# Output sum of the recurrence split into two channel halves, the second half moved one step later on the Vector queue

A Trainium2 kernel in raw Bass, reviewed for correctness before it was run.

## The reference

~~~python
import numpy as np
import jax
import jax.numpy as jnp
def _softmax(x, axis=-1):
    return jax.nn.softmax(x, axis=axis)
def _gelu(x):
    return jax.nn.gelu(x, approximate=True)
def _silu(x):
    return jax.nn.silu(x)
def _sigmoid(x):
    return jax.nn.sigmoid(x)
def _layernorm(x, axis=-1, eps=1e-05):
    m = jnp.mean(x, axis=axis, keepdims=True)
    v = jnp.var(x, axis=axis, keepdims=True)
    return (x - m) / jnp.sqrt(v + eps)
def _scatter_add(tgt, idx, src, axis=0):
    return tgt.at[idx].add(src)
def _segment_sum(src, seg, n):
    return jax.ops.segment_sum(src, seg, n)
kernel_name = 'mk_cond_resid_d2_seqx_r2_79a8fd'
def setup_inputs(seed: int=0):
    np.random.seed(seed)
    _w = jnp.asarray
    def _rec_inputs():
        import jax
        import jax.numpy as jnp
        _rk = jax.random.key(seed)
        x = -0.000125 + 0.9999 * jax.random.normal(jax.random.fold_in(_rk, 1), (32, 512, 512), jnp.float32)
        _lenS = 512 - jax.random.randint(jax.random.fold_in(_rk, 7), (32,), 0, max(1, 512 // 4) + 1, jnp.int32)
        _lenS2 = 512 - jax.random.randint(jax.random.fold_in(_rk, 8), (32,), 0, max(1, 512 // 4) + 1, jnp.int32)
        cond_1024 = 0.00513981 + 1.0024 * jax.random.normal(jax.random.fold_in(_rk, 11), (32, 512), jnp.float32)
        return (x, cond_1024)
    x, cond_1024 = _rec_inputs()
    def _L0_cond_setup():
        import jax, jax.numpy as jnp
        import numpy as np
        IN_FEATURES = 512
        OUT_FEATURES = 512
        BATCH = 32
        SEQ = 512
        EPS = 1e-08
        key = jax.random.key(seed)
        k1, k2, k3 = jax.random.split(key, 3)
        Efou = jax.random.normal(k1, (BATCH, SEQ, IN_FEATURES), dtype=jnp.float32)
        y = jax.random.normal(k2, (BATCH, IN_FEATURES), dtype=jnp.float32)
        weight = jax.random.normal(k3, (IN_FEATURES, OUT_FEATURES), dtype=jnp.float32)
        return {'Efou': Efou, 'y': y, 'weight': weight}
    _L0_cond_all = _L0_cond_setup()
    _L0_cond_in = {k: v for k, v in _L0_cond_all.items() if k in ('weight',)}
    del _L0_cond_all
    def _L1_cond_setup():
        import jax, jax.numpy as jnp
        import numpy as np
        import math
        N, T, D, H = (128, 256, 512, 512)
        key = jax.random.key(seed)
        k1, k2, k3, k4 = jax.random.split(key, 4)
        x = jax.random.normal(k1, (N, T, D), dtype=jnp.float32)
        h0 = jax.random.normal(k2, (N, H), dtype=jnp.float32)
        Wx = jax.random.normal(k3, (D, H), dtype=jnp.float32) / math.sqrt(D)
        Wh = jax.random.normal(k4, (H, H), dtype=jnp.float32) / math.sqrt(H)
        b = jnp.zeros((H,), dtype=jnp.float32)
        return {'x': x, 'h0': h0, 'Wx': Wx, 'Wh': Wh, 'b': b}
    _L1_cond_all = _L1_cond_setup()
    _L1_cond_in = {k: v for k, v in _L1_cond_all.items() if k in ('Wx', 'Wh', 'b')}
    del _L1_cond_all
    return {'x': x, 'cond_1024': cond_1024, 'L0_cond_weight': _L0_cond_in['weight'], 'L1_cond_Wx': _L1_cond_in['Wx'], 'L1_cond_Wh': _L1_cond_in['Wh'], 'L1_cond_b': _L1_cond_in['b']}
def reference(x, cond_1024, L0_cond_weight, L1_cond_Wx, L1_cond_Wh, L1_cond_b):
    import jax
    import jax.numpy as jnp
    def _L0_cond_ref(Efou, y, weight):
        import jax, jax.numpy as jnp
        import numpy as np
        IN_FEATURES = 512
        OUT_FEATURES = 512
        BATCH = 32
        SEQ = 512
        EPS = 1e-08
        scale = 1.0 / np.sqrt(np.float32(weight.shape[0]))
        ys = y * scale
        d = jax.lax.rsqrt(jnp.einsum('bi,io->bo', ys * ys, weight * weight) + EPS)
        out = jnp.einsum('bsi,io->bso', Efou * ys[:, None, :], weight) * d[:, None, :]
        return out
    def _L1_cond_ref(x, h0, Wx, Wh, b):
        import jax, jax.numpy as jnp
        import numpy as np
        import math
        N, T, D, H = (128, 256, 512, 512)
        xw = jnp.einsum('ntd,dh->nth', x, Wx) + b
        def step(h_prev, xw_t):
            h_next = jnp.tanh(xw_t + h_prev @ Wh)
            return (h_next, h_next)
        _, hs = jax.lax.scan(step, h0, jnp.swapaxes(xw, 0, 1))
        return jnp.swapaxes(hs, 0, 1)
    x = x + _L0_cond_ref(x, cond_1024, L0_cond_weight)
    x = x + _L1_cond_ref(x, cond_1024, L1_cond_Wx, L1_cond_Wh, L1_cond_b)
    return x
_drawn_inputs = setup_inputs
def setup_inputs(seed=0):
    import zlib
    import numpy as np
    out = dict(_drawn_inputs(seed))
    spreads = {'L1_cond_b': (0.0, 0.1)}
    factors = {}
    for name, (base, spread) in spreads.items():
        noise = np.random.default_rng([zlib.crc32(name.encode()), seed]).standard_normal(out[name].shape)
        drawn = base * np.exp(spread * noise) if base else spread * noise
        out[name] = jnp.asarray(drawn.astype(out[name].dtype))
    for name, factor in factors.items():
        out[name] = (out[name] * factor).astype(out[name].dtype)
    return out
~~~

## The kernel before

This version passed the check below.

~~~python
from contextlib import ExitStack
import concourse.bass as bass
from concourse import mybir
FP32 = mybir.dt.float32
FP32R = mybir.dt.float32r
FP16 = mybir.dt.float16
I32 = mybir.dt.int32
ALU = mybir.AluOpType
ACT = mybir.ActivationFunctionType
AX = mybir.AxisListType
P = 128
SQ = 32
EPS = 1e-8
LO = 1024.0
STEPS = 16
GROUP = 4
NG = STEPS // GROUP
STAGES = 3
def i_is(value, number):
    return isinstance(value, int) and value == number
def cond_resid_kernel(nc, x, cond, w0, wx, wh, bias, out):
    B, SEQ, F = x.shape
    FC = F // P
    NQ = P // SQ
    COLS = STEPS * B
    GCOLS = GROUP * B
    NBLK = SEQ // STEPS
    assert B == SQ and COLS == 512 and F == NQ * P and FC == NQ
    YSCALE = float(1.0 / F ** 0.5)
    HALVES = (slice(0, FC // 2), slice(FC // 2, FC))
    PAIR = 2 * GROUP
    x_blocks = x.rearrange("b (i t) (q n) -> i q b t n", t=STEPS, q=NQ)
    out_pairs = out.rearrange("b (j t) (q n) -> j q b t n", t=PAIR, q=NQ)
    with ExitStack() as ctx:
        def sb(name, shape, dt=FP32):
            return ctx.enter_context(nc.sbuf_tensor(name, shape, dt))
        def pb(name, shape=(P, 512)):
            return ctx.enter_context(nc.psum_tensor(name, list(shape), FP32))
        def sem(name):
            return ctx.enter_context(nc.semaphore(name))
        w0_raw, wx_raw, wh_raw = (sb(n, [P, FC, F]) for n in ("w0_raw", "wx_raw", "wh_raw"))
        w0_hi, w0_lo, wx_hi, wx_lo = (sb(n, [P, FC, F], FP32R) for n in ("w0_hi", "w0_lo", "wx_hi", "wx_lo"))
        wh_hi, wh_lo = (sb(n, [P, FC, F], FP16) for n in ("wh_hi", "wh_lo"))
        def raw_chunks(w, k):
            return w[:, k, :].rearrange("p (q m f) -> p m q f", q=NQ, m=FC)
        def part_chunks(w, k):
            return w[:, k, :].rearrange("p (m q f) -> p m q f", q=NQ, m=FC)
        bias_t = sb("bias_t", [P, FC])
        cond_rows = sb("cond_rows", [P, P])
        cond_t = sb("cond_t", [P, FC, B])
        ys_sq = sb("ys_sq", [P, FC, B])
        ys_cols = sb("ys_cols", [P, FC, GROUP, B])
        d_cols = sb("d_cols", [P, FC, STEPS, B])
        d_var, d_root, d_inv = (sb(n, [P, FC, B]) for n in ("d_var", "d_root", "d_inv"))
        wh_max, wh_max_all = sb("wh_max", [P, 1]), sb("wh_max_all", [P, 1])
        exps = sb("exps", [P, 3], I32)
        wh_up, wh_down, wh_down_lo = (sb(n, [P, 1]) for n in ("wh_up", "wh_down", "wh_down_lo"))
        table_warm = sb("table_warm", [P, FC])
        x_rows = sb("x_rows", [P, STEPS, FC, SQ])
        x_t = sb("x_t", [P, 2, FC, STEPS, B])
        xs = sb("xs", [P, NG, FC, GCOLS])
        xs_hi, xs_lo = (sb(n, [P, FC, COLS], FP32R) for n in ("xs_hi", "xs_lo"))
        zd = sb("zd", [P, 2, COLS])
        x1 = sb("x1", [P, 2, FC, COLS])
        x1_hi, x1_lo = (sb(n, [P, FC, COLS], FP32R) for n in ("x1_hi", "x1_lo"))
        xw = sb("xw", [P, 2, FC, COLS])
        pre_hi, pre = sb("pre_hi", [P, FC, B]), sb("pre", [P, FC, B])
        h_parts = sb("h_parts", [P, FC, 2, B], FP16)
        lo_max = sb("lo_max", [P, 2])
        y_t = sb("y_t", [P, 2, FC, GROUP, B])
        y_rows = sb("y_rows", [P, STEPS, FC, SQ])
        w_sq, wh_cols = x1[:, 0], x1[:, 1]
        rec_ps = [pb(f"rec_ps{i}", (P, FC // 2, 2, P)) for i in range(2)]
        h_ps = pb("h_ps", (P, FC, 2 * GROUP, B))
        mm_ps = [pb(f"mm_ps{i}") for i in range(4)]
        setup_ps = h_ps[:, :, 0, :]
        w0_in, wx_in, wh_in, cond_in, bias_in = (sem(n) for n in ("w0_in", "wx_in", "wh_in", "cond_in", "bias_in"))
        x_loaded = sem("x_loaded")
        stored = [sem(f"stored{k}") for k in range(2)]
        cond_ready, ys_sq_ready, w_sq_ready, d_var_ready, d_root_ready, d_ready = (
            sem(n) for n in ("cond_ready", "ys_sq_ready", "w_sq_ready", "d_var_ready", "d_root_ready", "d_ready"))
        var_done, first_done, max_ready, max_all_ready = (
            sem(n) for n in ("var_done", "first_done", "max_ready", "max_all_ready"))
        w0_hi_ready, w0_ready, wx_hi_ready, wx_ready, wh_cols_ready, wh_ready, dve_done = (
            sem(n) for n in ("w0_hi_ready", "w0_ready", "wx_hi_ready", "wx_ready", "wh_cols_ready", "wh_ready", "dve_done"))
        x_turned, xs_ready, xs_hi_ready, xs_lo_ready = (
            sem(n) for n in ("x_turned", "xs_ready", "xs_hi_ready", "xs_lo_ready"))
        z_done, zd_ready, x1_ready, x1_hi_ready, x1_lo_ready = (
            sem(n) for n in ("z_done", "zd_ready", "x1_ready", "x1_hi_ready", "x1_lo_ready"))
        xw_done, xw_ready = sem("xw_done"), sem("xw_ready")
        rec_done, pre_part, pre_ready, h_hi_ready, h_ready, h_seen, h_lo_ready = (
            [sem(f"{n}{i}") for i in range(2)] for n in ("rec_done", "pre_part", "pre_ready", "h_hi_ready", "h_ready",
                                                         "h_seen", "h_lo_ready"))
        y_ready, y_rows_ready = sem("y_ready"), sem("y_rows_ready")
        FIRST, LOOP_FROM, LOOP_TO = -2, 2, NBLK - 2
        assert LOOP_FROM % 2 == 0 and (LOOP_TO - LOOP_FROM) % 2 == 0
        def run_blocks(engine, block_body, pairs):
            for i in range(FIRST, LOOP_FROM):
                block_body(i, i >= 0, i >= -1, True, i % 2)
            if pairs:
                with engine.Fori(0, (LOOP_TO - LOOP_FROM) // 2) as j:
                    for parity in range(2):
                        block_body(j * 2 + (LOOP_FROM + parity), True, True, True, parity)
            else:
                with engine.Fori(LOOP_FROM, LOOP_TO) as i:
                    block_body(i, True, True, True, None)
            for i in range(LOOP_TO, NBLK):
                block_body(i, True, i + 1 < NBLK, i + 2 < NBLK, i % 2)
        TURN_OUT_AT = {1: 3, 7: 0, 10: 1, 13: 2}
        SCALE_OUT_AT = {2: 0, 4: 1, 6: 2, 8: 3}
        TURN_IN_AT = {3: 0, 9: 1, 11: 2, 12: 3}
        X1_HIGH_AT = {3: 0, 5: 1, 7: 2, 9: 3}
        XS_HIGH_AT = {8: 0, 11: 1, 13: 2, 14: 3}
        XW_OUT_AT = {12: 0, 13: 1, 14: 2, 15: 3}
        LAYER0_UNITS = [(m, half) for m in range(FC) for half in range(2)]
        LAYER1_UNITS = [(0, 0), (1, 0), (2, 0), (0, 1), (1, 1), (3, 0), (2, 1), (3, 1)]
        block = ctx.enter_context(nc.Block())
        @block.sync
        def _(sp):
            def quarter(q):
                return slice(q * SQ, (q + 1) * SQ)
            def load_weight(w_raw, w, loaded):
                rows = w.rearrange("(q c f) n -> q f c n", q=NQ, c=FC)
                for q in range(NQ):
                    sp.dma_start(w_raw[quarter(q)], rows[q]).then_inc(loaded, 16)
            def load(n):
                if not i_is(n, 0):
                    sp.wait_ge(x_turned, n * NG)
                for q in range(NQ):
                    sp.dma_start(x_rows[quarter(q)].rearrange("p t c f -> p t (c f)"), x_blocks[n, q]).then_inc(x_loaded, 16)
            def store(i, pair):
                sp.wait_ge(y_rows_ready, i * NG + 2 * pair + 2)
                for q in range(NQ):
                    sp.dma_start(out_pairs[i * 2 + pair, q],
                                 y_rows[quarter(q), pair * PAIR:(pair + 1) * PAIR].rearrange("p t c f -> p t (c f)")
                                 ).then_inc(stored[pair], 16)
            cond_quarters = cond.rearrange("b (q n) -> q b n", q=NQ)
            for q in range(NQ):
                sp.dma_start(cond_rows[quarter(q)], cond_quarters[q]).then_inc(cond_in, 16)
            load(0)
            load_weight(w0_raw, w0, w0_in)
            load_weight(wx_raw, wx, wx_in)
            load_weight(wh_raw, wh, wh_in)
            def block_body(i, load_next):
                if not i_is(i, 0):
                    store(i - 1, 1)
                if load_next:
                    load(i + 3)
                store(i, 0)
            load(1)
            load(2)
            for i in range(LOOP_FROM):
                block_body(i, True)
            with sp.Fori(LOOP_FROM, NBLK - STAGES) as i:
                block_body(i, True)
            for i in range(NBLK - STAGES, NBLK):
                block_body(i, False)
            store(NBLK - 1, 1)
            for pair in range(2):
                sp.wait_ge(stored[pair], NBLK * NQ * 16)
        @block.gpsimd
        def _(pool):
            g = nc.gpsimd
            def scale_in(n, grp, par):
                pool.wait_ge(x_turned, n * NG + grp + 1)
                g.tensor_tensor(xs[:, grp], x_t[:, par, :, grp * GROUP:(grp + 1) * GROUP, :].rearrange("p c t b -> p c (t b)"),
                                ys_cols[:].rearrange("p c t b -> p c (t b)"), ALU.mult).then_inc(xs_ready, 1)
            def xs_low(n, grp):
                pool.wait_ge(xs_hi_ready, n * NG + grp + 1)
                cols = slice(grp * GCOLS, (grp + 1) * GCOLS)
                g.tensor_tensor(xs_lo[:, :, cols], xs[:, grp], xs_hi[:, :, cols].bitcast(FP32),
                                ALU.subtract).then_inc(xs_lo_ready, 1)
            def x1_sum(n, m, par):
                pool.wait_ge(zd_ready, n * FC + m + 1)
                g.tensor_tensor(x1[:, par, m, :], zd[:, m % 2, :], x_t[:, par, m].rearrange("p t b -> p (t b)"),
                                ALU.add).then_inc(x1_ready, 1)
            def x1_low(n, m, par):
                pool.wait_ge(x1_hi_ready, n * FC + m + 1)
                g.tensor_tensor(x1_lo[:, m, :], x1[:, par, m, :], x1_hi[:, m, :].bitcast(FP32),
                                ALU.subtract).then_inc(x1_lo_ready, 1)
            def block_body(i, rec, prod, turn, par):
                if i_is(i, -1):
                    pool.wait_ge(wx_hi_ready, FC)
                    for k in range(FC):
                        g.tensor_tensor(part_chunks(wx_lo, k), raw_chunks(wx_raw, k),
                                        part_chunks(wx_hi, k).bitcast(FP32), ALU.subtract).then_inc(wx_ready, 1)
                    pool.wait_ge(max_ready, 1)
                    g.partition_all_reduce(wh_max_all[:], wh_max[:], P, bass.bass_isa.ReduceOp.max).then_inc(max_all_ready, 1)
                if prod:
                    x1_sum(i + 1, 0, 1 - par)
                if turn:
                    scale_in(i + 2, 0, par)
                if prod:
                    x1_low(i + 1, 0, 1 - par)
                    for m in (1, 2):
                        x1_sum(i + 1, m, 1 - par)
                        x1_low(i + 1, m, 1 - par)
                    x1_sum(i + 1, 3, 1 - par)
                    x1_low(i + 1, 3, 1 - par)
                if turn:
                    scale_in(i + 2, 1, par)
                    xs_low(i + 2, 0)
                    scale_in(i + 2, 2, par)
                    xs_low(i + 2, 1)
                    scale_in(i + 2, 3, par)
                    xs_low(i + 2, 2)
                    xs_low(i + 2, 3)
            pool.wait_ge(ys_sq_ready, 1)
            run_blocks(pool, block_body, True)
        @block.vector
        def _(dve):
            v = nc.vector
            done = [0]
            def link(ins):
                done[0] += 1
                ins.then_inc(dve_done, 1)
                dve.wait_ge(dve_done, done[0])
            v.memset(h_parts[:], 0.0).then_inc(h_hi_ready[0], 1)
            dve.wait_ge(cond_in, NQ * 16)
            v.transpose(cond_t[:], cond_rows[:].rearrange("p (c f) -> p c f", c=FC)).then_inc(cond_ready, 1)
            dve.wait_ge(cond_ready, 1)
            for t in range(GROUP):
                last = v.tensor_scalar(ys_cols[:, :, t, :], cond_t[:], YSCALE, None, ALU.mult)
            link(last)
            v.tensor_tensor(ys_sq[:], ys_cols[:, :, 0, :], ys_cols[:, :, 0, :], ALU.mult).then_inc(ys_sq_ready, 1)
            def setup_layer0():
                dve.wait_ge(w0_in, NQ * 16)
                for k in range(FC):
                    v.tensor_tensor(part_chunks(w_sq, k), raw_chunks(w0_raw, k), raw_chunks(w0_raw, k),
                                    ALU.mult).then_inc(w_sq_ready, 1)
                dve.wait_ge(w0_hi_ready, FC)
                for k in range(FC):
                    v.tensor_tensor(part_chunks(w0_lo, k), raw_chunks(w0_raw, k),
                                    part_chunks(w0_hi, k).bitcast(FP32), ALU.subtract).then_inc(w0_ready, 1)
                dve.wait_ge(var_done, 1)
                v.tensor_scalar(d_var[:], setup_ps, EPS, None, ALU.add).then_inc(d_var_ready, 1)
                dve.wait_ge(d_root_ready, 1)
                link(v.reciprocal(d_inv[:], d_root[:]))
                link(v.tensor_tensor(d_var[:], d_var[:], d_inv[:], ALU.mult))
                link(v.tensor_tensor(d_var[:], d_var[:], d_inv[:], ALU.mult))
                link(v.tensor_scalar(d_var[:], d_var[:], -0.5, 1.5, ALU.mult, ALU.add))
                link(v.tensor_tensor(d_var[:], d_var[:], d_inv[:], ALU.mult))
                for t in range(STEPS):
                    v.tensor_copy(d_cols[:, :, t, :], d_var[:]).then_inc(d_ready, 1)
                dve.wait_ge(wh_in, NQ * 16)
                v.tensor_reduce(wh_max[:], wh_raw[:].rearrange("p c n -> p (c n)"), AX.X, ALU.max,
                                apply_absolute_value=True).then_inc(max_ready, 1)
                dve.wait_ge(d_ready, STEPS)
            def setup_recurrence():
                dve.wait_ge(max_all_ready, 1)
                link(v.tensor_single_scalar(exps[:, 0:1], wh_max_all[:].bitcast(I32), 23, op=ALU.logical_shift_right))
                link(v.tensor_scalar(exps[:, 0:1], exps[:, 0:1], 32.0, None, ALU.max))
                link(v.tensor_scalar(exps[:, 1:2], exps[:, 0:1], -1.0, 268.0, ALU.mult, ALU.add))
                link(v.tensor_scalar(exps[:, 2:3], exps[:, 0:1], -14.0, None, ALU.add))
                link(v.tensor_single_scalar(wh_up[:].bitcast(I32), exps[:, 1:2], 23, op=ALU.logical_shift_left))
                link(v.tensor_single_scalar(wh_down[:].bitcast(I32), exps[:, 2:3], 23, op=ALU.logical_shift_left))
                link(v.tensor_scalar(wh_down_lo[:], wh_down[:], 1.0 / LO, None, ALU.mult))
                wh_scaled = w0_raw
                dve.wait_ge(wh_cols_ready, FC)
                link(v.tensor_scalar(wh_scaled[:], wh_cols, wh_up[:], None, ALU.mult))
                link(v.tensor_copy(wh_hi[:], wh_scaled[:]))
                link(v.tensor_tensor(wh_scaled[:], wh_scaled[:], wh_hi[:], ALU.subtract))
                v.tensor_scalar(wh_lo[:], wh_scaled[:], LO, None, ALU.mult).then_inc(wh_ready, 1)
            def turn_in(n, grp, par):
                if grp == 0:
                    dve.wait_ge(x_loaded, (n + 1) * (NQ * 16))
                v.transpose(x_t[:, par, :, grp * GROUP:(grp + 1) * GROUP, :].rearrange("p c t b -> p t c b"),
                            x_rows[:, grp * GROUP:(grp + 1) * GROUP]).then_inc(x_turned, 1)
            def scale_out(n, m):
                dve.wait_ge(z_done, n * FC + m + 1)
                if not (i_is(n, 0) and m < 2):
                    dve.wait_ge(x1_ready, n * FC + m - 1)
                v.tensor_tensor(zd[:, m % 2, :], mm_ps[m][:],
                                d_cols[:, m].rearrange("p t b -> p (t b)"), ALU.mult).then_inc(zd_ready, 1)
            def sum_out(grp, par):
                at = grp % 2 * GROUP
                v.tensor_tensor(y_t[:, grp % 2], h_ps[:, :, at:at + GROUP, :],
                                x1[:, par, :, grp * GCOLS:(grp + 1) * GCOLS].rearrange("p c (t b) -> p c t b", t=GROUP),
                                ALU.add).then_inc(y_ready, 1)
            def turn_out(i, grp):
                dve.wait_ge(y_ready, i * NG + grp + 1)
                if grp % 2 == 0 and not i_is(i, 0):
                    dve.wait_ge(stored[grp // 2], i * (NQ * 16))
                v.transpose(y_rows[:, grp * GROUP:(grp + 1) * GROUP], y_t[:, grp % 2].rearrange("p c t b -> p t c b")).then_inc(y_rows_ready, 1)
            def pre_high(n, half, s, par):
                dve.wait_ge(rec_done[half], n + 1)
                v.scalar_tensor_tensor(out=pre_hi[:, HALVES[half]], in0=rec_ps[half][:, :, 0, 0:B], scalar=wh_down[:],
                                       in1=xw[:, par, HALVES[half], s * B:(s + 1) * B], op0=ALU.mult,
                                       op1=ALU.add).then_inc(pre_part[half], 1)
            def pre_cross(n, half):
                dve.wait_ge(pre_part[half], n + 1)
                v.scalar_tensor_tensor(out=pre[:, HALVES[half]], in0=rec_ps[half][:, :, 1, 0:B], scalar=wh_down_lo[:],
                                       in1=pre_hi[:, HALVES[half]], op0=ALU.mult,
                                       op1=ALU.add).then_inc(pre_ready[half], 1)
            def h_low(n, half, s):
                dve.wait_ge(h_ready[half], n + 1).then_inc(h_seen[half], 1)
                v.tensor_tensor_reduce(out=h_parts[:, HALVES[half], 1, :],
                                       in0=h_ps[:, HALVES[half], s % (2 * GROUP), :],
                                       in1=h_parts[:, HALVES[half], 0, :], scale=LO, scalar=0.0, op0=ALU.subtract,
                                       op1=ALU.max, accum_out=lo_max[:, half:half + 1]).then_inc(h_lo_ready[half], 1)
            def block_body(i, rec, prod, turn, par):
                if i_is(i, -1):
                    setup_layer0()
                for s in range(STEPS):
                    n = i * STEPS + s
                    if rec:
                        if s == 0:
                            dve.wait_ge(xw_ready, i * FC + FC)
                        pre_high(n, 0, s, par)
                        pre_high(n, 1, s, par)
                        pre_cross(n, 0)
                        pre_cross(n, 1)
                        if s in TURN_OUT_AT and not (i_is(i, 0) and s == 1):
                            grp = TURN_OUT_AT[s]
                            turn_out(i if s > 1 else i - 1, grp)
                    if prod and s in SCALE_OUT_AT:
                        scale_out(i + 1, SCALE_OUT_AT[s])
                    if turn and s in TURN_IN_AT:
                        turn_in(i + 2, TURN_IN_AT[s], par)
                    if i_is(i, -1) and s == max(SCALE_OUT_AT):
                        setup_recurrence()
                    if rec:
                        for half in range(2):
                            h_low(n, half, s)
                        if s % GROUP == GROUP - 1:
                            sum_out(s // GROUP, par)
                if i_is(i, -1):
                    dve.wait_ge(xw_ready, FC)
                    dve.wait_ge(first_done, 1)
                    link(v.tensor_tensor(xw[:, 0, :, 0:B], setup_ps, xw[:, 0, :, 0:B], ALU.add))
            run_blocks(dve, block_body, True)
            turn_out(NBLK - 1, NG - 1)
        @block.scalar
        def _(act):
            a = nc.scalar
            def xs_high(n, grp):
                act.wait_ge(xs_ready, n * NG + grp + 1)
                if grp == 0 and not i_is(n, 0):
                    act.wait_ge(z_done, n * FC)
                a.activation(xs_hi[:, :, grp * GCOLS:(grp + 1) * GCOLS], xs[:, grp], ACT.Copy).then_inc(xs_hi_ready, 1)
            def x1_high(n, m, par):
                act.wait_ge(x1_ready, n * FC + m + 1)
                if m == 0 and not i_is(n, 0):
                    act.wait_ge(xw_done, n * FC)
                a.activation(x1_hi[:, m, :], x1[:, par, m, :], ACT.Copy).then_inc(x1_hi_ready, 1)
            def xw_out(n, m, par):
                act.wait_ge(xw_done, n * FC + m + 1)
                a.activation(xw[:, par, m, :], mm_ps[m][:], ACT.Identity, bias=bias_t[:, m:m + 1]).then_inc(xw_ready, 1)
            def step(n, s):
                for half in range(2):
                    act.wait_ge(pre_ready[half], n + 1)
                    a.activation(h_parts[:, HALVES[half], 0, :], pre[:, HALVES[half]], ACT.Tanh).then_inc(h_hi_ready[half], 1)
                for half in range(2):
                    a.activation(h_ps[:, HALVES[half], s % (2 * GROUP), :], pre[:, HALVES[half]],
                                 ACT.Tanh).then_inc(h_ready[half], 1)
            def block_body(i, rec, prod, turn, par):
                if i_is(i, -1):
                    act.wait_ge(wx_in, NQ * 16)
                    for k in range(FC):
                        a.activation(part_chunks(wx_hi, k), raw_chunks(wx_raw, k), ACT.Copy).then_inc(wx_hi_ready, 1)
                    act.wait_ge(wh_in, NQ * 16)
                    for k in range(FC):
                        a.activation(part_chunks(wh_cols, k), raw_chunks(wh_raw, k), ACT.Copy).then_inc(wh_cols_ready, 1)
                for s in range(STEPS):
                    if rec:
                        step(i * STEPS + s, s)
                    if prod:
                        if s in X1_HIGH_AT:
                            x1_high(i + 1, X1_HIGH_AT[s], 1 - par)
                    if turn and s in XS_HIGH_AT:
                        xs_high(i + 2, XS_HIGH_AT[s])
                    if prod and s in XW_OUT_AT:
                        xw_out(i + 1, XW_OUT_AT[s], 1 - par)
                if i_is(i, -2):
                    act.wait_ge(d_var_ready, 1)
                    a.activation(d_root[:], d_var[:], ACT.Sqrt).then_inc(d_root_ready, 1)
                    act.wait_ge(bias_in, NQ * 16)
                    a.activation(table_warm[:], bias_t[:], ACT.Tanh)
            with nc.allow_non_contiguous_dma(reason="512 values of the bias, once"):
                bias_quarters = bias.rearrange("(q c f) -> q f c", q=NQ, c=FC)
                for q in range(NQ):
                    act.dma_start(bias_t[q * SQ:(q + 1) * SQ], bias_quarters[q]).then_inc(bias_in, 16)
            act.wait_ge(w0_in, NQ * 16)
            for k in range(FC):
                a.activation(part_chunks(w0_hi, k), raw_chunks(w0_raw, k), ACT.Copy).then_inc(w0_hi_ready, 1)
            run_blocks(act, block_body, True)
        @block.tensor
        def _(pe):
            mm = nc.tensor.matmul
            def cols(m):
                return slice(m * P, (m + 1) * P)
            def setup_layer0():
                pe.wait_ge(ys_sq_ready, 1)
                pe.wait_ge(w_sq_ready, FC)
                for m in range(FC):
                    for k in range(FC):
                        last = mm(setup_ps[:, m, :], w_sq[:, k, cols(m)], ys_sq[:, k, :],
                                  start=(k == 0), stop=(k == FC - 1))
                last.then_inc(var_done, 1)
            def setup_recurrence():
                pe.wait_ge(wh_cols_ready, FC)
                pe.wait_ge(d_var_ready, 1)
                for m in range(FC):
                    for k in range(FC):
                        last = mm(setup_ps[:, m, :], wh_cols[:, k, cols(m)], cond_t[:, k, :],
                                  start=(k == 0), stop=(k == FC - 1))
                last.then_inc(first_done, 1)
            def product(m, half, w_h, w_l, v_h, v_l, before_chunk=None):
                for k in range(FC)[HALVES[half]]:
                    if before_chunk is not None:
                        before_chunk(k)
                    mm(mm_ps[m][:], w_l[:, k, cols(m)], v_h[:, k, :], start=(k == 0), stop=False)
                    mm(mm_ps[m][:], w_h[:, k, cols(m)], v_h[:, k, :], start=False, stop=False)
                    last = mm(mm_ps[m][:], w_h[:, k, cols(m)], v_l[:, k, :], start=False, stop=(k == FC - 1))
                return last
            def layer0_unit(n, u):
                m, half = LAYER0_UNITS[u]
                if u == 0:
                    pe.wait_ge(xs_hi_ready, n * NG + NG)
                    pe.wait_ge(xs_lo_ready, n * NG + NG)
                if half == 0 and not i_is(n, 0):
                    pe.wait_ge(xw_ready, (n - 1) * FC + m + 1)
                last = product(m, half, w0_hi, w0_lo, xs_hi, xs_lo)
                if half:
                    last.then_inc(z_done, 1)
            def layer1_unit(n, u):
                m, half = LAYER1_UNITS[u]
                def x1_chunk(k):
                    pe.wait_ge(x1_hi_ready, n * FC + k + 1)
                    pe.wait_ge(x1_lo_ready, n * FC + k + 1)
                if half == 0:
                    pe.wait_ge(zd_ready, n * FC + m + 1)
                last = product(m, half, wx_hi, wx_lo, x1_hi, x1_lo, x1_chunk if m == 0 else None)
                if half:
                    last.then_inc(xw_done, 1)
            def step(i, s):
                n = i * STEPS + s
                def cross(half, ks):
                    for m in range(FC)[HALVES[half]]:
                        for k in ks:
                            mm(rec_ps[half][:, m % 2, 1, 0:B], wh_lo[:, k, cols(m)], h_parts[:, k, 0, :],
                               start=(m % 2 == 0 and k == 0), stop=False, skip_group_check=True)
                pe.wait_ge(h_hi_ready[0], n + 1)
                cross(0, (0, 1))
                if not i_is(n, 0):
                    pe.wait_ge(pre_ready[1], n)
                cross(1, (0, 1))
                if not i_is(n, 0):
                    pe.wait_ge(h_hi_ready[1], n)
                cross(0, (2, 3))
                cross(1, (2, 3))
                for k_half in range(2):
                    if not i_is(n, 0):
                        pe.wait_ge(h_lo_ready[k_half], n)
                    for half in range(2):
                        for m in range(FC)[HALVES[half]]:
                            for k in range(FC)[HALVES[k_half]]:
                                last = mm(rec_ps[half][:, m % 2, :, 0:B], wh_hi[:, k, cols(m)], h_parts[:, k, :, :],
                                          start=False, stop=(m % 2 == 1 and k == FC - 1), skip_group_check=True)
                        if k_half:
                            last.then_inc(rec_done[half], 1)
            def block_body(i, rec, prod, turn, par):
                if i_is(i, -1):
                    setup_layer0()
                    pe.wait_ge(w0_ready, FC)
                if i_is(i, 0):
                    pe.wait_ge(wh_ready, 1)
                for s in range(STEPS):
                    if rec:
                        step(i, s)
                    if i_is(i, -1) and s == STEPS // 2:
                        setup_recurrence()
                        pe.wait_ge(wx_ready, FC)
                    if prod and s < STEPS // 2:
                        layer0_unit(i + 1, s)
                    if prod and s >= STEPS // 2:
                        layer1_unit(i + 1, s - STEPS // 2)
            run_blocks(pe, block_body, False)
_INS = ["x", "cond_1024", "L0_cond_weight", "L1_cond_Wx", "L1_cond_Wh", "L1_cond_b"]
def kernel(**inputs):
    import numpy as np
    import concourse.bacc as bacc
    from concourse.bass_utils import run_bass_kernel_spmd
    nc = bacc.Bacc("TRN2", target_bir_lowering=False, num_devices=1)
    arrays, args = {}, []
    for name in _INS:
        a = np.ascontiguousarray(inputs[name])
        arrays[f"in_{name}_dram"] = a
        args.append(nc.dram_tensor(f"in_{name}_dram", a.shape, mybir.dt.from_np(a.dtype), kind="ExternalInput").ap())
    shape = inputs["x"].shape
    out = nc.dram_tensor("out_dram", shape, FP32, kind="ExternalOutput").ap()
    cond_resid_kernel(nc, *args, out)
    r = run_bass_kernel_spmd(nc, [arrays], core_ids=[0])
    return r.results[0]["out_dram"]
~~~

## The change

The residual sum `h_ps + x1` for each group of four time steps used to be one Vector instruction over all four feature chunks, issued at the group's last step. It now becomes two shorter instructions, one per half of the chunks. The first stays at the group's last step and the second goes into the first step of the next group, so that less Vector work sits on the recurrence's critical path at any one step. The `y_ready` counts double to match, and a trailing call handles the last group of the last block.

~~~diff
--- before.py
+++ after.py
@@ -271,15 +271,15 @@
                 if not (i_is(n, 0) and m < 2):
                     dve.wait_ge(x1_ready, n * FC + m - 1)
                 v.tensor_tensor(zd[:, m % 2, :], mm_ps[m][:],
                                 d_cols[:, m].rearrange("p t b -> p (t b)"), ALU.mult).then_inc(zd_ready, 1)
-            def sum_out(grp, par):
-                at = grp % 2 * GROUP
-                v.tensor_tensor(y_t[:, grp % 2], h_ps[:, :, at:at + GROUP, :],
-                                x1[:, par, :, grp * GCOLS:(grp + 1) * GCOLS].rearrange("p c (t b) -> p c t b", t=GROUP),
+            def sum_out(grp, half, par):
+                c, at = HALVES[half], grp % 2 * GROUP
+                v.tensor_tensor(y_t[:, grp % 2, c], h_ps[:, c, at:at + GROUP, :],
+                                x1[:, par, c, grp * GCOLS:(grp + 1) * GCOLS].rearrange("p c (t b) -> p c t b", t=GROUP),
                                 ALU.add).then_inc(y_ready, 1)
             def turn_out(i, grp):
-                dve.wait_ge(y_ready, i * NG + grp + 1)
+                dve.wait_ge(y_ready, (i * NG + grp + 1) * 2)
                 if grp % 2 == 0 and not i_is(i, 0):
                     dve.wait_ge(stored[grp // 2], i * (NQ * 16))
                 v.transpose(y_rows[:, grp * GROUP:(grp + 1) * GROUP], y_t[:, grp % 2].rearrange("p c t b -> p t c b")).then_inc(y_rows_ready, 1)
             def pre_high(n, half, s, par):
@@ -322,14 +322,17 @@
                     if rec:
                         for half in range(2):
                             h_low(n, half, s)
                         if s % GROUP == GROUP - 1:
-                            sum_out(s // GROUP, par)
+                            sum_out(s // GROUP, 0, par)
+                        if s % GROUP == 0 and not i_is(n, 0):
+                            sum_out((s // GROUP - 1) % NG, 1, par if s else 1 - par)
                 if i_is(i, -1):
                     dve.wait_ge(xw_ready, FC)
                     dve.wait_ge(first_done, 1)
                     link(v.tensor_tensor(xw[:, 0, :, 0:B], setup_ps, xw[:, 0, :, 0:B], ALU.add))
             run_blocks(dve, block_body, True)
+            sum_out(NG - 1, 1, (NBLK - 1) % 2)
             turn_out(NBLK - 1, NG - 1)
         @block.scalar
         def _(act):
             a = nc.scalar
~~~

## The check

The check is the build for the chip, then a run in the instruction-level simulator with its race detector on. The run must end, and the outputs must be finite and agree with the reference within bounds. The ways it can end:

A. it passes
B. a data race: two accesses to the same memory (SBUF, PSUM or DRAM) that nothing orders, a PSUM bank conflict among them
C. a semaphore race: a wait that different increments can meet, or an increment or clear that is not ordered with a wait and can change what the wait sees
D. deadlock or hang: instructions wait on each other for ever, whether the build finds the cycle, the simulator stops, or the run times out
E. NaN or inf turns up in an output or on the way
F. wrong values: finite, but they differ from the reference by more than the check allows
G. a read of memory that was never written or still holds another tile's data, or an access out of bounds
H. the build refuses the kernel: no space, an operand or instruction that the hardware rules do not allow, or a check of the builder such as low-precision accumulation
I. the chip stops the program with an error

## The review, before the run

**`y_ready` counts.** Only `sum_out` increments it and only `turn_out` waits on it, both on the Vector queue.
- Block 0 skips the sum at `n == 0`, so it gives 7 increments (s=3,4,7,8,11,12,15). Every later block gives 8, so block i starts at 8i-1 and reaches 8i at s=0.
- The wait is `(i * NG + grp + 1) * 2`, and `TURN_OUT_AT` places the calls before the sums of the same step.
- At s=1, group 3 of block i-1 needs 8i and has 8i.
- At s=7, group 0 needs 8i+2 and has it from s=3 and s=4.
- At s=10, group 1 needs 8i+4; s=7 and s=8 supply it.
- At s=13, group 2 needs 8i+6; s=11 and s=12 supply it.
- After the last block the count is 255. The trailing `sum_out(NG - 1, 1, ...)` makes 256, and `turn_out(NBLK - 1, NG - 1)` waits for 256.
- Every wait equals all increments issued so far, so no early pass and no hang is possible.

**`x1` across the block edge.** This place deserves the least trust. The late half of group 3 runs at s=0 of block i and reads `x1[:, 1 - par, 2:4, 384:512]`. In the same block Pool's `x1_sum(i + 1, m, 1 - par)` overwrites that parity.
- Pool first waits `pool.wait_ge(zd_ready, n * FC + m + 1)`. `scale_out(i+1, m)` raises it at s=2, 4, 6 and 8, after the s=0 sum in the Vector queue.
- `turn_out` at s=1 also waits for that sum's `y_ready`, so its completion is observed before s=2.
- The parity `par if s else 1 - par` is right: block 1 at s=0 reads parity 0, which is block 0. The final call uses 31 % 2 = 1.
- The data is present: the earlier `dve.wait_ge(xw_ready, i * FC + FC)` follows transitively from every `x1` chunk of that block.

**`h_ps` slots and banks.** The tile is 4 KiB per partition, so chunks 0–1 fill one 2 KiB bank and chunks 2–3 the next.
- The late sum follows `h_low(n, 1, s)`, which waits `h_ready[1] >= n + 1`, so Scalar's write to bank 1 for that step has finished.
- Scalar's next write there needs `pre_ready[1] >= n + 2`. That comes from `pre_cross(n+1, 1)`, later in the Vector queue than the sum.
- The early sum is guarded the same way by `pre_ready[0]`. The previous version relied on the same ordering.
- Slots: group 0 uses 0–3, the late read is at s=4, and Scalar rewrites slot 0 at s=8. Group 1 uses 4–7, read at s=8 and rewritten from s=12. Group 2 is read at s=12 and its slots are rewritten from the next s=0. Group 3 is read at the next s=0 and rewritten from s=4.
- Tensor writes `h_ps` only through `setup_ps`, before the recurrence starts.

**`y_t` reuse.** There are two slots by `grp % 2`. Slot 0 is written at s=3,4, read at s=7, written at s=11,12 and read at s=13. Slot 1 is written at s=7,8, read at s=10, written at s=15 and the next s=0, and read at s=1. Each overwrite follows its reader in the same queue by several instructions. The two halves touch disjoint bytes.

**Output path.** `y_rows_ready` and `stored` counts are unchanged, since `turn_out` runs at the same steps.

**Shapes and build.** All three operands become [128, 2, 4, 32], with one PSUM input and one SBUF input. `HALVES` slices in this position already exist in `pre_high`. The wait expression stays affine in the loop register, as others already are. `i_is(n, 0)` is true only for the literal first step.

**Numerics.** The same additions are made on the same elements.

Chances: A 94%, B 2.5%, C 0.5%, D 0.5%, E 0.2%, F 1%, G 0.4%, H 0.7%, I 0.2%.

Forecast: A

## The result

The version passed the check.

## Which parts matter

Each of these was run through the same check:

- the change without its part at lines 332 to 332 (from `turn_out(NBLK - 1, NG - 1)`) of the kernel before: deadlocked ("DeadlockException: Deadlock detected! / simulate(): machine quiescent with 6 timeline(s) still parked — deadlock: /   core 0 I-2075: parked on SemWait { wait: SyncWait { sync_type: semaphore, id: 150, ant_name: Some("y_ready"), wait_mode: sem_ge_imm, wait_value: Some(256), wait_reg: None }, receive_overhead_ns: 7 }")

## Why

The change cuts one Vector instruction into two and moves the second half across a step boundary, and once per block across a block boundary. Four things had to keep holding.

**The `y_ready` count.** Only `sum_out` raises it, and only `turn_out` waits on it.
- Block 0 skips the late sum through `not i_is(n, 0)` and gives 7 increments. Blocks 1 to 31 give 8 each. The loop total is 7 + 31 × 8 = 255.
- The last wait is `(i * NG + grp + 1) * 2` with i = 31 and grp = 3, which is 256. The added `sum_out(NG - 1, 1, (NBLK - 1) % 2)` supplies the missing one.

The run without that line decides this point. It stopped with `y_ready` parked on `wait_value: Some(256)`. In code order, all remaining `sum_out` calls come before `turn_out(NBLK - 1, NG - 1)` on the Vector queue. The final turn therefore waits for an increment that nothing later can give. The message counts 6 parked timelines and shows one. By the code, sync's `store(NBLK - 1, 1)` would be stuck behind it, since it needs `y_rows_ready` at 128.

**Where the late half sits.** Within a step `turn_out` is issued before `sum_out`, so each late sum must fall in an earlier step than its turn.
- The late sums are at s = 4, 8, 12 and the next 0. The turns, from `TURN_OUT_AT`, are at 7, 10, 13 and the next 1.
- Groups 2 and 3 have their turn in the very next step, with no step to spare. Moving either turn one step earlier would put its wait ahead of its own increment in one in-order queue, which is a hang (not run).
- Leaving the wait undoubled would let it pass early, so it would no longer cover the sum's write to `y_t` (not run).

**`x1` over the block edge.** The late sum of group 3 runs at s = 0 of block i and reads parity `1 - par`. Pool's `x1_sum(i + 1, m, 1 - par)` overwrites that parity in the same block.
- Pool first waits `pool.wait_ge(zd_ready, n * FC + m + 1)`, and `scale_out` raises it no earlier than s = 2.
- Between the two, `turn_out` at s = 1 waits for 8i, which includes the late sum's completion.
- `par if s else 1 - par` selects the old block's buffer. Plain `par` would have added the wrong block's residual (not run).

**`h_ps` slots and banks.** The late sum follows `h_low(n, 1, s)`, which waits on `h_ready[1]`, so Scalar's write of that step is finished.
- Scalar's next write to that bank needs `pre_ready[1]` from `pre_cross(n + 1, 1)`. That instruction waits on `pre_part[1]`, raised by a `pre_high` issued after the sum.
- The slots read are rewritten four steps after the late sum: read at s = 4, 8, 12, 0 and rewritten from s = 8, 12, 0, 4.

The pass, with the race detector on, agrees with all four. Only the trailing line was tested by removal. The parity choice, the first-step guard and the doubled wait rest on reading the code. Nothing shown gives timing, so whether the split shortens the critical path is open.

## On a chip

The Trainium skill ("PSUM — Partial Sum Buffer") says hardware neither arbitrates nor stalls when two engines touch the same bank and quadrant at once. The Vector and Scalar turns on `h_ps` therefore rest on the `h_ready`, `pre_part` and `pre_ready` waits in the code and on the order of the Vector queue. No chip run or timing is shown.

## The review in hindsight

The review was right, and the deciding step was the full count: 7 increments in block 0, 8 in each later block, "After the last block the count is 255", with the trailing call making 256. The run without that call stopped on exactly the wait for 256, so this count is confirmed by a run. The review also picked the block edge of `x1` as the least trusted place and closed it with the `zd_ready` wait and the parity expression; the pass agrees.

One argument is thinner than the code allows. For `y_t` the review says that "Each overwrite follows its reader in the same queue by several instructions". Distance in a queue is not an order by itself. The firmer line is `dve.wait_ge(pre_part[half], n + 1)` in `pre_cross`. At the step after a turn it waits for a `pre_high` issued behind that turn, so the in-order queue has passed the turn before the next sum into that slot is issued. The conclusion does not change.

## What to carry to other kernels

When one instruction is split and part of it moves into the next trip, count the semaphore over the whole run: the first trip loses an increment and something after the loop must return it. Here dropping that one trailing call left a wait for 256 that nothing could meet. Check also that each moved producer still stands before its waiter when both share one in-order queue. For data read across the trip boundary, work out which of the two buffers it is and which wait holds back the next writer.
